# A change to a kernel

A Trainium2 kernel in raw Bass. Each change is traced through the code before it is run; then its result is given, and at the end why.

## The inputs

From the reference program:

~~~python
kernel_name = 'mk_gnn_preln_d1_gnn_r8_38d407'
_drawn_inputs = setup_inputs
def setup_inputs(seed: int=0):
    np.random.seed(seed)
    _w = jnp.asarray
    def _rec_inputs():
        import jax
        import jax.numpy as jnp
        _gk = jax.random.key(seed)
        x = -0.0001006 + 1 * jax.random.normal(jax.random.fold_in(_gk, 1), (6250, 96), jnp.float32)
        _s = jax.random.randint(jax.random.fold_in(_gk, 2), (50000,), 0, 6250, jnp.int32)
        _d = jax.random.randint(jax.random.fold_in(_gk, 3), (50000,), 0, 6250, jnp.int32)
        _loop = jnp.arange(6250, dtype=jnp.int32)
        src = jnp.concatenate([_s, _d, _loop])
        dst = jnp.concatenate([_d, _s, _loop])
        _o = jnp.argsort(dst, stable=True)
        src = src[_o]
        dst = dst[_o]
        edge_attr_96 = 5.93493e-05 + 1.00006 * jax.random.normal(jax.random.fold_in(_gk, 11), (106250, 96), jnp.float32)
        return (x, src, dst, edge_attr_96)
    x, src, dst, edge_attr_96 = _rec_inputs()
    def _L0_gnn_setup():
        import jax, jax.numpy as jnp
        import numpy as np
        N_NODES = 6250
        N_EDGES = 100000
        NIN = 96
        NOUT = 96
        key = jax.random.key(seed)
        ks = jax.random.split(key, 10)
        s = 1.0 / np.sqrt(NIN)
        so = 1.0 / np.sqrt(NOUT)
        return {'x': jax.random.normal(ks[0], (N_NODES, NIN), dtype=jnp.float32), 'edge_index': jax.random.randint(ks[1], (2, N_EDGES), 0, N_NODES, dtype=jnp.int64), 'edge_attr': jax.random.normal(ks[2], (N_EDGES, NIN), dtype=jnp.float32), 'W_edge': jax.random.uniform(ks[3], (NIN, NIN), jnp.float32, -s, s), 'b_edge': jax.random.uniform(ks[4], (NIN,), jnp.float32, -s, s), 'eps': jnp.zeros((), dtype=jnp.float32), 'W1': jax.random.uniform(ks[5], (NOUT, NIN), jnp.float32, -s, s), 'b1': jax.random.uniform(ks[6], (NOUT,), jnp.float32, -s, s), 'W2': jax.random.uniform(ks[7], (NOUT, NOUT), jnp.float32, -so, so), 'b2': jax.random.uniform(ks[8], (NOUT,), jnp.float32, -so, so)}
    _L0_gnn_all = _L0_gnn_setup()
    _L0_gnn_in = {k: v for k, v in _L0_gnn_all.items() if k in ('W_edge', 'b_edge', 'eps', 'W1', 'b1', 'W2', 'b2')}
    del _L0_gnn_all
    return {'x': x, 'src': src, 'dst': dst, 'edge_attr_96': edge_attr_96, 'L0_gnn_W_edge': _L0_gnn_in['W_edge'], 'L0_gnn_b_edge': _L0_gnn_in['b_edge'], 'L0_gnn_eps': _L0_gnn_in['eps'], 'L0_gnn_W1': _L0_gnn_in['W1'], 'L0_gnn_b1': _L0_gnn_in['b1'], 'L0_gnn_W2': _L0_gnn_in['W2'], 'L0_gnn_b2': _L0_gnn_in['b2']}
def setup_inputs(seed=0):
    import zlib
    import numpy as np
    out = dict(_drawn_inputs(seed))
    spreads = {}
    factors = {'L0_gnn_b1': 6.168}
    for name, (base, spread) in spreads.items():
        noise = np.random.default_rng([zlib.crc32(name.encode()), seed]).standard_normal(out[name].shape)
        drawn = base * np.exp(spread * noise) if base else spread * noise
        out[name] = jnp.asarray(drawn.astype(out[name].dtype))
    for name, factor in factors.items():
        out[name] = (out[name] * factor).astype(out[name].dtype)
    return out
~~~

## The kernel

This version passes the check below. Parts that the changes do not touch are left out, as marked.

~~~python
from contextlib import ExitStack
import numpy as np
import concourse.bass as bass
from concourse import mybir
ALU = mybir.AluOpType
ACT = mybir.ActivationFunctionType
F32 = mybir.dt.float32
I32 = mybir.dt.int32
AX = mybir.AxisListType
EDGE_TILE = 128
SIDE_TILES = 10
SIDES = 2
HALF_TILES = 5
WINDOW = 128
BANK = 512
LN_EPS = 1e-5
LAST_SIDES = (8, 5, 2)
SLOTS = 2
NODE_PARTS = 125
NODE_RUN = 5
LN_COLS = 10
LN_PARTS = ((0, 10), (10, 30), (30, 50))
ACT_CHUNKS = 3
RAW_PARTS = ((0, 10), (10, 20))
BASE_COLS = 4
FIRST_BURST = 10
BOUND_ROWS = 96
Z_SPLIT = 320
BASE_FROM = 2
HIDDEN_ONES_AT = 16
def engine_spread(parts):
    whole = parts - parts % 16
    return [(0, whole)] + ([(whole, parts)] if whole < parts else [])
def batch_plan(tiles):
    rest = tiles - SIDES * sum(LAST_SIDES)
    assert rest % (SIDES * SIDE_TILES) == 0
    return [SIDE_TILES] * (rest // (SIDES * SIDE_TILES)) + list(LAST_SIDES)
def gnn_layer(nc, x, edge_t, src_tiles, dst_tiles, dst_rows, w_edge_t, b_edge,
              eps, w1_t, b1, w2_t, b2, out):
    N, D = x.shape
    E = edge_t.shape[1]
    TILES, TAIL = E // EDGE_TILE, E % EDGE_TILE
    plan = batch_plan(TILES)
    BATCHES = len(plan)
    LAST = BATCHES - 1
    side = plan
    tiles_of = [SIDES * m for m in side]
    MOST = max(tiles_of)
    first_tile = [sum(tiles_of[:c]) for c in range(BATCHES)]
    halves = [[(s, t, min(t + HALF_TILES, n)) for s in range(SIDES) for t in range(0, n, HALF_TILES)] for n in side]
    adds_to = [sum(len(h) for h in halves[:c]) for c in range(BATCHES + 1)]
    half_at = [{(s, t0): i for i, (s, t0, _) in enumerate(h)} for h in halves]
    gathers_to = [{(s, t0): sum(t1 - u0 for k in range(c % SLOTS, c + 1, SLOTS) for (u, u0, t1) in halves[k]
                                if (u, u0) == (s, t0)) for (s, t0, _) in halves[c]} for c in range(BATCHES)]
    NP, RUN = NODE_PARTS, NODE_RUN
    BLOCK = NP * RUN
    BLOCKS = N // BLOCK
    COLS = N // NP
    base_steps = [(j, min(j + BASE_COLS, COLS)) for j in range(0, COLS, BASE_COLS)]
    BASES = len(base_steps)
    LN_CHUNKS = COLS // LN_COLS
    z_parts = [(0, Z_SPLIT), (Z_SPLIT, BLOCK)]
    assert sum(tiles_of) == TILES
    assert N == BLOCKS * BLOCK and COLS % LN_COLS == 0 and SIDES * BATCHES <= BOUND_ROWS
    assert BASE_FROM + BASES <= HIDDEN_ONES_AT < BATCHES and Z_SPLIT % NODE_RUN == 0
    assert 0 < TAIL and HALF_TILES * D <= BANK and (RUN - 1) * D + WINDOW <= BANK and BASE_COLS * NP <= BANK
    spread = engine_spread(NP)
    h_table = nc.dram_tensor("h_table", (N, D), F32, kind="Internal").ap()
    with ExitStack() as ctx:
        def sb(name, shape, dt=F32):
            return ctx.enter_context(nc.sbuf_tensor(name, shape, dt))
        def psum(name, shape, dt=F32):
            return ctx.enter_context(nc.psum_tensor(name, shape, dt))
        def sem(name):
            return ctx.enter_context(nc.semaphore(name))
        x_all = sb("x_all", [NP, COLS * D])
        h_all = sb("h_all", [NP, COLS * D])
        hidden = sb("hidden", [D + 1, N])
        stats = sb("stats", [NP, COLS, 6])
        raw_stats = sb("raw_stats", [128, SIDES * SIDE_TILES, 6])
        LN_ALL = COLS + SIDES * SIDE_TILES
# ... lines 82 to 85 left out
        rstd = sb("rstd", [128, LN_ALL])
        shift = sb("shift", [128, LN_ALL])
        eps_col = sb("eps_col", [128, 1])
        acc = sb("acc", [D, N + WINDOW])
        scale_eps = sb("scale_eps", [D, 1])
        scale_one_eps = sb("scale_one_eps", [D, 1])
        w_edge = sb("w_edge", [D + 1, D])
        w1 = sb("w1", [D, D])
        b1_col = sb("b1_col", [D, 1])
# ... lines 95 to 103 left out
        dst_rel = sb("dst_rel", [128, TILES + 1 + MOST])
# ... lines 105 to 112 left out
        edge_ps = [[psum(f"edge_ps{s}{i}", [128, BANK]) for i in range(2)] for s in range(SIDES)]
        prep_ps = [psum(f"prep_ps{s}", [128, BANK]) for s in range(2)]
        agg_ps = psum("agg_ps", [128, BANK])
        const_ps = psum("const_ps", [128, BANK])
# ... lines 117 to 122 left out
        late_weights_in = sem("late_weights_in")
        ident_made = sem("ident_made")
        iota_made = sem("iota_made")
        consts_copied = sem("consts_copied")
        ones_set = sem("ones_set")
        hidden_ones_set = sem("hidden_ones_set")
        dve_step = sem("dve_step")
        var_ready = sem("var_ready")
        std_done = sem("std_done")
        norm_ready = sem("norm_ready")
# ... lines 133 to 142 left out
        base_put = sem("base_put")
        x_again_in = sem("x_again_in")
# ... lines 145 to 153 left out
        relu_done = sem("relu_done")
        select_made = sem("select_made")
        agg_done = sem("agg_done")
        side_summed = sem("side_summed")
        acc_summed = sem("acc_summed")
        offsets_made = sem("offsets_made")
        z_done = sem("z_done")
        mlp_relu_done = sem("mlp_relu_done")
        mlp2_done = sem("mlp2_done")
        result_done = sem("result_done")
        stored = sem("stored")
        x_dram = x.rearrange("(p j) d -> p (j d)", p=NP)
        table_dram = h_table.rearrange("(p j) d -> p (j d)", p=NP)
        x_by_block = x.rearrange("(w p i) d -> p w (i d)", p=NP, i=RUN)
        out_dram = out.rearrange("(w p i) d -> p w (i d)", p=NP, i=RUN)
        x_blocks = h_all[:].rearrange("p (w c) -> p w c", w=BLOCKS)
        hidden_by_run = hidden[0:D, :].rearrange("f (w i p) -> f w p i", p=NP, i=RUN)
        acc_nodes = acc[:, 0:N].rearrange("f (p j) -> f j p", p=NP)
        iota_ps = const_ps[:, 0:WINDOW]
        tail_ps = prep_ps[0][:, 0:D]
        bounds_ps = prep_ps[1][:, 0:2 * BOUND_ROWS]
        z_banks = [[agg_ps, prep_ps[0]], [prep_ps[1], const_ps]]
        def chunk_of(c):
            return slice(c * LN_COLS * D, (c + 1) * LN_COLS * D)
        def edges_of(c):
            return edge_t[:, first_tile[c] * EDGE_TILE:(first_tile[c] + tiles_of[c]) * EDGE_TILE]
        N_WEIGHTS = 2
        N_LATE_WEIGHTS = 5
        block = ctx.enter_context(nc.Block())
        @block.sync
        def _(sp):
            sp.dma_start(src_all[:, 0:tiles_of[0]], src_tiles[:, 0:tiles_of[0]]).then_inc(src_first_in, 16)
            for c in range(LN_CHUNKS):
                for a, b in spread:
                    sp.dma_start(x_all[a:b, chunk_of(c)], x_dram[a:b, chunk_of(c)]).then_inc(x_in[c], 16)
            sp.dma_start(w_edge[0:D, :], w_edge_t).then_inc(weights_in, 16)
            sp.dma_start(w_edge[D:D + 1, :], b_edge.rearrange("(a d) -> a d", a=1)).then_inc(weights_in, 16)
            sp.dma_start(dst_by_row[:], dst_rows).then_inc(dst_rows_in, 16)
            def store_table(c):
                if c < ACT_CHUNKS:
                    sp.wait_ge(h_by_act, c + 1)
                else:
                    sp.wait_ge(h_by_dve, c - ACT_CHUNKS + 1)
                for a, b in spread:
                    sp.dma_start(table_dram[a:b, chunk_of(c)], h_all[a:b, chunk_of(c)]).then_inc(table_stored, 16)
            def load_edges(c):
                n = tiles_of[c] * EDGE_TILE
                sp.dma_start(edge_in[c % SLOTS][0:D, 0:n], edges_of(c)).then_inc(edges_in[c % SLOTS], 16)
            store_table(0)
            load_edges(0)
            store_table(1)
            sp.dma_start(src_all[:, tiles_of[0]:TILES + 1], src_tiles[:, tiles_of[0]:TILES + 1]).then_inc(src_rest_in, 16)
            for c in range(2, LN_CHUNKS):
                store_table(c)
            sp.dma_start(dst_all[:], dst_tiles).then_inc(dst_in, 16)
            sp.dma_start(edge_tail_in[0:D, :], edge_t[:, TILES * EDGE_TILE:E]).then_inc(tail_in, 16)
            load_edges(1)
            sp.dma_start(scale_eps[:], eps.rearrange("(a b) -> a b", a=1).broadcast_to((D, 1))).then_inc(late_weights_in, 16)
            sp.dma_start(w1[:], w1_t).then_inc(late_weights_in, 16)
            sp.dma_start(b1_col[:], b1.rearrange("(d a) -> d a", a=1)).then_inc(late_weights_in, 16)
            sp.dma_start(w2[0:D, 0:D], w2_t).then_inc(late_weights_in, 16)
            sp.dma_start(w2[D:D + 1, 0:D], b2.rearrange("(a d) -> a d", a=1)).then_inc(late_weights_in, 16)
            for c in range(SLOTS, BATCHES):
                sp.wait_ge(edge_done, c - SLOTS + 1)
                load_edges(c)
            sp.wait_ge(table_stored, 16 * len(spread) * LN_CHUNKS)
            sp.wait_ge(base_put, BASES)
            for a, b in spread:
                sp.dma_start(x_blocks[a:b, :, :], x_by_block[a:b, :, :]).then_inc(x_again_in, 16)
            for c in range(BLOCKS):
                sp.wait_ge(result_done, c + 1)
                for a, b in spread:
                    sp.dma_start(out_dram[a:b, c, :], x_blocks[a:b, c, :]).then_inc(stored, 16)
            sp.wait_ge(stored, 16 * BLOCKS * len(spread))
        @block.gpsimd
        def _(pool):
            nc.gpsimd.memset(ident[:], 0.0).then_inc(ident_made, 1)
            pool.wait_ge(ident_made, 1)
            nc.gpsimd.affine_select(out=ident[:], in_=ident[:], compare_op=ALU.not_equal, fill=1.0, base=0,
                                    pattern=[[-1, 128]], channel_multiplier=1).then_inc(ident_made, 1)
            nc.gpsimd.iota(iota_sb[:], [[1, WINDOW]], base=0, channel_multiplier=0,
                           allow_small_or_imprecise_dtypes=True).then_inc(iota_made, 1)
            def gather(table, c, s, t):
                at = (s * SIDE_TILES + t) * D
                tile = first_tile[c] + s * side[c] + t
                nc.gpsimd.indirect_dma_start(
                    out=gathered[c % SLOTS][:, at:at + D], out_offset=None, in_=table,
                    in_offset=bass.IndirectOffsetOnAxis(ap=src_all[:, tile:tile + 1], axis=0),
                ).then_inc(gather_in[c % SLOTS][s][t // HALF_TILES], 16)
            pool.wait_ge(src_first_in, 16)
            first = [(s, t) for s in range(SIDES) for t in range(side[0])]
            for s, t in first[:FIRST_BURST]:
                gather(x, 0, s, t)
            pool.wait_ge(norm_ready, len(LN_PARTS))
            for s, t in first[FIRST_BURST:]:
                gather(x, 0, s, t)
            pool.wait_ge(src_rest_in, 16)
            pool.wait_ge(table_stored, 16 * len(spread) * LN_CHUNKS)
            nc.gpsimd.indirect_dma_start(
                out=tail_gathered[:], out_offset=None, in_=h_table,
                in_offset=bass.IndirectOffsetOnAxis(ap=src_all[0:TAIL, TILES:TILES + 1], axis=0),
            ).then_inc(tail_gather_in, 16)
            for c in range(1, BATCHES):
                for s, t0, t1 in halves[c]:
                    if c >= SLOTS:
                        pool.wait_ge(added, adds_to[c - SLOTS] + half_at[c - SLOTS][(s, t0)] + 1)
                    for t in range(t0, t1):
                        gather(h_table, c, s, t)
        @block.scalar
        def _(act):
            act.wait_ge(iota_made, 1)
            nc.scalar.copy(iota_ps, iota_sb[:]).then_inc(consts_copied, 1)
            def deviation(k):
                cols = slice(*LN_PARTS[k])
                act.wait_ge(var_ready, k + 1)
                nc.scalar.activation(std[0:NP, cols], spread2[0:NP, cols], ACT.Sqrt, bias=eps_col[0:NP, :],
                                     scale=1.0 / D).then_inc(std_done, 1)
            def normalise(c):
                act.wait_ge(norm_ready, [c * LN_COLS < b for _, b in LN_PARTS].index(True) + 1)
                for col in range(c * LN_COLS, (c + 1) * LN_COLS):
                    at = slice(col * D, (col + 1) * D)
                    last = nc.scalar.activation(h_all[:, at], x_all[:, at], ACT.Relu,
                                                bias=shift[0:NP, col:col + 1], scale=rstd[0:NP, col:col + 1])
                last.then_inc(h_by_act, 1)
            deviation(0)
            normalise(0)
            deviation(1)
            normalise(1)
            deviation(2)
            normalise(2)
            for k, (t0, t1) in enumerate(RAW_PARTS):
                cols = slice(COLS + t0, COLS + t1)
                act.wait_ge(raw_var_ready, k + 1)
                nc.scalar.activation(std[:, cols], spread2[:, cols], ACT.Sqrt,
                                     bias=eps_col[:], scale=1.0 / D).then_inc(raw_std_done, 1)
            for c in range(BATCHES):
                for i, (s, t0, t1) in enumerate(halves[c]):
                    act.wait_ge(added, adds_to[c] + i + 1)
                    part = msg[c % 2][:, (s * side[c] + t0) * D:(s * side[c] + t1) * D]
                    nc.scalar.activation(part, part, ACT.Relu).then_inc(relu_done, 1)
                if c == 1:
                    act.wait_ge(tail_added, 1)
                    nc.scalar.activation(msg_tail[:], msg_tail[:], ACT.Relu).then_inc(tail_relu_done, 1)
            act.wait_ge(hidden_ones_set, 1)
            act.wait_ge(late_weights_in, 16 * N_LATE_WEIGHTS)
            for c in range(BLOCKS):
                for i, (n0, n1) in enumerate(z_parts):
                    act.wait_ge(z_done, len(z_parts) * c + i + 1)
                    nc.scalar.activation(hidden_by_run[:, c, n0 // RUN:n1 // RUN, :],
                                         z_banks[c % 2][i][0:D, 0:n1 - n0].rearrange("f (p i) -> f p i", i=RUN),
                                         ACT.Relu, bias=b1_col[:, 0:1]).then_inc(mlp_relu_done, 1)
        @block.tensor
        def _(pe):
            def edge_features(c):
                pe.wait_ge(edges_in[c % SLOTS], 16 * (c // SLOTS + 1))
                for i, (s, t0, t1) in enumerate(halves[c]):
                    if c >= 1:
                        before = half_at[c - 1][(s, t0)]
                        pe.wait_ge(added, adds_to[c - 1] + before + 1)
                    for t in range(t0, t1):
                        tile = s * side[c] + t
                        mm = pe.matmul(edge_ps[s][t0 // HALF_TILES][:, (t - t0) * D:(t - t0 + 1) * D],
                                       edge_in[c % SLOTS][:, tile * EDGE_TILE:(tile + 1) * EDGE_TILE], w_edge[:],
                                       start=True, stop=True)
                mm.then_inc(edge_done, 1)
            pe.wait_ge(ident_made, 2)
            pe.wait_ge(bounds_min_max, 2)
            for k in range(2):
                mm = pe.matmul(bounds_ps[:, k * BOUND_ROWS:(k + 1) * BOUND_ROWS],
                               first_last[:, k:k + 1].broadcast_to((BOUND_ROWS, 128)),
                               ident[0:BOUND_ROWS, 0:BOUND_ROWS], start=True, stop=True)
            mm.then_inc(bounds_spread, 1)
            pe.wait_ge(weights_in, 16 * N_WEIGHTS)
            pe.wait_ge(ones_set, 1)
            pe.wait_ge(tail_in, 16)
            pe.matmul(tail_ps[0:TAIL, :], edge_tail_in[:], w_edge[:], start=True, stop=True).then_inc(tail_edge_done, 1)
            edge_features(0)
            def turn_base(k):
                j0, j1 = base_steps[k]
                if k == 0:
                    pe.wait_ge(h_by_act, ACT_CHUNKS)
                    pe.wait_ge(h_by_dve, LN_CHUNKS - ACT_CHUNKS)
                    pe.wait_ge(tail_added, 1)
                if k >= 2:
                    pe.wait_ge(base_put, k - 1)
                for j in range(j0, j1):
                    mm = pe.transpose(prep_ps[k % 2][0:D, (j - j0) * NP:(j - j0 + 1) * NP],
                                      h_all[:, j * D:(j + 1) * D], ident[0:NP, 0:NP])
                mm.then_inc(h_turned, 1)
            window = pe.alloc_register("pe_window")
            pe.reg_mov(window, 1)
            def sum_windows(c):
                if c == 0:
                    pe.wait_ge(bounds_ready, 2)
                span = pe.value_load(bounds_i[0:1, 2 * BOUND_ROWS + c:2 * BOUND_ROWS + c + 1], min_val=0, max_val=N - 1)
                pe.wait_ge(relu_done, adds_to[c + 1])
                if c == LAST:
                    pe.wait_ge(tail_relu_done, 1)
                with pe.Fori(0, span + 1, WINDOW):
                    this_window = pe.snap(window)
                    pe.wait_ge(select_made, this_window)
                    pe.wait_ge(acc_summed, this_window)
                    for s in range(SIDES):
                        tail = c == LAST and s == SIDES - 1
                        for t in range(side[c]):
                            tile = s * side[c] + t
                            mm = pe.matmul(agg_ps[0:D, s * WINDOW:(s + 1) * WINDOW], msg[c % 2][:, tile * D:(tile + 1) * D],
                                           select[:, tile, :], start=(t == 0), stop=(t == side[c] - 1 and not tail))
                        if tail:
                            mm = pe.matmul(agg_ps[0:D, s * WINDOW:(s + 1) * WINDOW], msg_tail[:],
                                           select[0:TAIL, tiles_of[c], :], start=False, stop=True)
                    mm.then_inc(agg_done, 1)
                    pe.reg_add(window, window, 1)
            for c in range(BATCHES):
                if 0 <= c - BASE_FROM < BASES:
                    turn_base(c - BASE_FROM)
                if c >= 1:
                    sum_windows(c - 1)
                if c + 1 < BATCHES:
                    if c == 0:
                        pe.wait_ge(ones_set, 2)
                    edge_features(c + 1)
            sum_windows(LAST)
            def hidden_sums(c):
                if c >= 2:
                    pe.wait_ge(mlp_relu_done, len(z_parts) * (c - 1))
                for i, (n0, n1) in enumerate(z_parts):
                    pe.matmul(z_banks[c % 2][i][0:D, 0:n1 - n0], w1[:], acc[:, c * BLOCK + n0:c * BLOCK + n1],
                              start=True, stop=True).then_inc(z_done, 1)
            pe.wait_ge(late_weights_in, 16 * N_LATE_WEIGHTS)
            pe.wait_ge(base_put, BASES)
            pe.wait_ge(acc_summed, pe.snap(window))
            hidden_sums(0)
            pe.wait_ge(select_made, pe.snap(window))
            for c in range(BLOCKS):
                if c + 1 < BLOCKS:
                    hidden_sums(c + 1)
                pe.wait_ge(mlp_relu_done, len(z_parts) * (c + 1))
                if c >= 4:
                    pe.wait_ge(result_done, c - 3)
                for i in range(RUN):
                    mm = pe.matmul(edge_ps[c % 2][c // 2 % 2][0:NP, i * D:i * D + WINDOW], hidden[:, (c * RUN + i) * NP:(c * RUN + i + 1) * NP],
                                   w2[:], start=True, stop=True)
                mm.then_inc(mlp2_done, 1)
        @block.vector
        def _(dve):
            steps = [0]
            def ordered(instruction):
                steps[0] += 1
                instruction.then_inc(dve_step, 1)
                dve.wait_ge(dve_step, steps[0])
# ... lines 405 to 408 left out
            nc.vector.memset(edge_tail_in[D:D + 1, :], 1.0).then_inc(ones_set, 1)
            def combine(of, at, count, parts):
                cols = slice(at, at + count)
                nc.vector.tensor_tensor(gap[0:parts, cols], of[:, :, 1], of[:, :, 4], ALU.subtract)
                nc.vector.tensor_tensor(spread2[0:parts, cols], of[:, :, 2], of[:, :, 5], ALU.add)
                ordered(nc.vector.tensor_tensor(mean2[0:parts, cols], of[:, :, 1], of[:, :, 4], ALU.add))
                ordered(nc.vector.tensor_tensor(gap[0:parts, cols], gap[0:parts, cols], gap[0:parts, cols], ALU.mult))
                return nc.vector.scalar_tensor_tensor(spread2[0:parts, cols], gap[0:parts, cols], D / 4.0,
                                                      spread2[0:parts, cols], ALU.mult, ALU.add)
            def scale_and_shift(at, count, parts):
                cols = slice(at, at + count)
                ordered(nc.vector.reciprocal(rstd[0:parts, cols], std[0:parts, cols]))
                return nc.vector.scalar_tensor_tensor(shift[0:parts, cols], mean2[0:parts, cols], -0.5,
                                                      rstd[0:parts, cols], ALU.mult, ALU.mult)
            def chunk_stats(c):
                dve.wait_ge(x_in[c], 16 * len(spread))
                for col in range(c * LN_COLS, (c + 1) * LN_COLS):
                    last = nc.vector.bn_stats(stats[:, col, :], x_all[:, col * D:(col + 1) * D])
                return last
            def part_var(k):
                c0, c1 = LN_PARTS[k]
                combine(stats[:, c0:c1, :], c0, c1 - c0, NP).then_inc(var_ready, 1)
            def part_scale(k):
                c0, c1 = LN_PARTS[k]
                dve.wait_ge(std_done, k + 1)
                return scale_and_shift(c0, c1 - c0, NP)
# ... lines 435 to 457 left out
            def raw_var(k):
                k0, k1 = RAW_PARTS[k]
                for s, t0, t1 in halves[0]:
                    if k0 <= s * SIDE_TILES + t0 < k1:
                        dve.wait_ge(gather_in[0][s][t0 // HALF_TILES], 16 * gathers_to[0][(s, t0)])
                        for n in range(s * SIDE_TILES + t0, s * SIDE_TILES + t1):
                            last = nc.vector.bn_stats(raw_stats[:, n, :], gathered[0][:, n * D:(n + 1) * D])
                ordered(last)
                combine(raw_stats[:, k0:k1, :], COLS + k0, k1 - k0, 128).then_inc(raw_var_ready, 1)
            def raw_normalise(k):
                k0, k1 = RAW_PARTS[k]
                dve.wait_ge(raw_std_done, k + 1)
                ordered(scale_and_shift(COLS + k0, k1 - k0, 128))
                for n in range(k0, k1):
                    tile = gathered[0][:, n * D:(n + 1) * D]
                    col = COLS + n
                    last = nc.vector.tensor_scalar(tile, tile, rstd[:, col:col + 1], shift[:, col:col + 1],
                                                   ALU.mult, ALU.add)
                ordered(last)
                rows = gathered[0][:, k0 * D:k1 * D]
                return nc.vector.tensor_scalar(rows, rows, 0.0, None, ALU.max)
# ... lines 479 to 500 left out
            nc.vector.tensor_scalar(dst_rel[:, TILES:TILES + 1], dst_all[:, TILES:TILES + 1],
                                    bounds_f[:, last_side:last_side + 1], None, ALU.subtract).then_inc(offsets_made, 1)
            def make_select(at, tiles):
                nc.vector.tensor_tensor(
                    select[:, 0:tiles, :],
                    iota_ps.unsqueeze(1).broadcast_to((128, tiles, WINDOW)),
                    dst_rel[:, bass.ds(at, tiles)].unsqueeze(2).broadcast_to((128, tiles, WINDOW)),
                    ALU.is_equal).then_inc(select_made, 1)
            dve.wait_ge(consts_copied, 1)
            dve.wait_ge(offsets_made, 1)
            make_select(0, tiles_of[0])
            raw_var(1)
            nc.vector.memset(acc[:], 0.0).then_inc(acc_summed, 1)
            ordered(raw_normalise(1))
            window = dve.alloc_register("dve_window")
            dve.reg_mov(window, 1)
            over = dve.alloc_register("dve_over")
            below = dve.alloc_register("dve_below")
            node = [dve.alloc_register(f"dve_node{s}") for s in range(SIDES)]
            def add_sums(s, first, at):
                dve.reg_mov(node[s], first + at - N)
                dve.reg_alu(below, node[s], 31, ALU.logical_shift_right)
                dve.reg_mul(node[s], node[s], below)
                dve.reg_add(node[s], node[s], N)
                cols = bass.ds(dve.snap(node[s], min_val=0, max_val=N), WINDOW)
                return nc.vector.tensor_tensor(acc[:, cols], acc[:, cols], agg_ps[0:D, s * WINDOW:(s + 1) * WINDOW],
                                               ALU.add)
            def sum_windows(c):
                firsts = [dve.value_load(bounds_i[0:1, SIDES * c + s:SIDES * c + s + 1], min_val=0, max_val=N - 1)
                          for s in range(SIDES)]
                span = dve.value_load(bounds_i[0:1, 2 * BOUND_ROWS + c:2 * BOUND_ROWS + c + 1], min_val=0, max_val=N - 1)
                at = first_tile[c]
                tiles = tiles_of[c] + (c == LAST)
                step = 0 if c == LAST else tiles
                widest = tiles if c == LAST else max(tiles, tiles_of[c + 1] + (c + 1 == LAST))
                with dve.Fori(0, span + 1, WINDOW) as done:
                    this_window = dve.snap(window)
                    dve.wait_ge(agg_done, this_window)
                    nc.vector.tensor_scalar(dst_rel[:, at:at + tiles], dst_rel[:, at:at + tiles], float(-WINDOW), None,
                                            ALU.add).then_inc(offsets_made, 1)
                    dve.wait_ge(acc_summed, this_window)
                    add_sums(0, firsts[0], done).then_inc(side_summed, 1)
                    if c == LAST:
                        dve.wait_ge(side_summed, this_window)
                        add_sums(1, firsts[1], done).then_inc(acc_summed, 1)
                    dve.reg_mov(over, span - done - WINDOW)
                    dve.reg_alu(over, over, 31, ALU.logical_shift_right)
                    dve.reg_mul(over, over, step)
                    dve.reg_add(over, over, at)
                    dve.wait_ge(offsets_made, this_window + 1)
                    make_select(dve.snap(over, min_val=at, max_val=at + step), widest)
                    if c < LAST:
                        dve.wait_ge(side_summed, this_window)
                        add_sums(1, firsts[1], done).then_inc(acc_summed, 1)
                    dve.reg_add(window, window, 1)
            def put_base(k):
                j0, j1 = base_steps[k]
                if k == 0:
                    dve.wait_ge(late_weights_in, 16 * N_LATE_WEIGHTS)
                    ordered(nc.vector.tensor_scalar(scale_one_eps[:], scale_eps[:], 1.0, None, ALU.add))
                dve.wait_ge(h_turned, k + 1)
                dve.wait_ge(acc_summed, dve.snap(window))
                nc.vector.scalar_tensor_tensor(
                    acc_nodes[:, j0:j1, :], prep_ps[k % 2][0:D, 0:(j1 - j0) * NP].rearrange("f (j p) -> f j p", p=NP),
                    scale_one_eps[:, 0:1], acc_nodes[:, j0:j1, :], ALU.mult, ALU.add).then_inc(base_put, 1)
            for c in range(BATCHES):
                slot = c % SLOTS
                if c == LAST:
                    sum_windows(c - 1)
                dve.wait_ge(edge_done, c + 1)
                for s, t0, t1 in halves[c]:
                    i = t0 // HALF_TILES
# ... lines 573 to 575 left out
                    nc.vector.tensor_tensor(msg[c % 2][:, at * D:at * D + n], edge_ps[s][i][:, 0:n],
                                            gathered[slot][:, to * D:to * D + n], ALU.add).then_inc(added, 1)
                if c == 1:
                    dve.wait_ge(tail_edge_done, 1)
                    dve.wait_ge(tail_gather_in, 16)
                    nc.vector.tensor_tensor(msg_tail[:], tail_ps[0:TAIL, :], tail_gathered[:],
                                            ALU.add).then_inc(tail_added, 1)
                if 1 <= c < LAST:
                    if 0 < c - BASE_FROM <= BASES:
                        dve.wait_ge(base_put, c - BASE_FROM)
                    sum_windows(c - 1)
                if 0 <= c - BASE_FROM < BASES:
                    put_base(c - BASE_FROM)
                if c == HIDDEN_ONES_AT:
                    nc.vector.memset(hidden[D:D + 1, :], 1.0).then_inc(hidden_ones_set, 1)
            sum_windows(LAST)
            dve.wait_ge(x_again_in, 16 * len(spread))
            for c in range(BLOCKS):
                dve.wait_ge(mlp2_done, c + 1)
                nc.vector.tensor_tensor(x_blocks[:, c, :], x_blocks[:, c, :], edge_ps[c % 2][c // 2 % 2][0:NP, 0:RUN * D],
                                        ALU.add).then_inc(result_done, 1)
def kernel(x, src, dst, edge_attr_96, L0_gnn_W_edge, L0_gnn_b_edge, L0_gnn_eps, L0_gnn_W1, L0_gnn_b1, L0_gnn_W2,
           L0_gnn_b2):
# ... lines 599 to 601 left out
    E, D = edge.shape
    plan = batch_plan(E // EDGE_TILE)
    ends = np.cumsum([n for n in plan for _ in range(SIDES)])
    def by_tile(index):
        tiles = -(-E // EDGE_TILE)
        return np.pad(index, (0, tiles * EDGE_TILE - E)).reshape(tiles, EDGE_TILE).T
    def by_side(index):
        rows = [np.resize(part, SIDE_TILES * EDGE_TILE) for part in np.split(index, ends[:-1] * EDGE_TILE)]
        return np.stack(rows + rows[-1:] * (BOUND_ROWS - len(rows)))
# ... lines 611 to 626 left out
    for name, a in laid_out.items():
        a = np.ascontiguousarray(a)
        arrays[f"{name}_dram"] = a
        args[name] = nc.dram_tensor(f"{name}_dram", a.shape, mybir.dt.from_np(a.dtype), kind="ExternalInput").ap()
    out = nc.dram_tensor("out_dram", x.shape, F32, kind="ExternalOutput").ap()
# ... lines 632 to 635 left out
~~~

## The check

Each version is built for the chip and then run in the instruction-level simulator with its race detector on. The run must end, and the outputs must be finite and agree with the reference within bounds. A version can fail by a data race, a semaphore race, a deadlock, NaN or inf, wrong values, a read of memory that it has not written, or a refusal by the build. The simulator fills memory that was never written with NaN and refuses most reads of bytes that still belong to an earlier tile. The race detector takes semaphore waits and drains, with what follows from them, as order. Queue order serves between TensorE's matmuls and transposes, except in the row-tile case below; on another engine it does not order a compute instruction's write after an earlier compute instruction's read, whatever the distance. It also counts as data races, when nothing orders them, two engines on one PSUM bank and 32-partition quadrant, reads included; two matmuls from different row tiles of one tiling mode into one bank and quadrant; and two Pool instructions in which different Q7 cores both read or both write the same 16 partitions, the cores being counted from each operand's start partition. A wait on an engine's compute instruction covers its earlier compute instructions. Most reads of SBUF or PSUM bytes last written under another tensor's name are refused, padding included.

## Change 1, to the kernel above

~~~diff
--- before.py
+++ after.py
@@ -14,20 +14,21 @@
 WINDOW = 128
 BANK = 512
 LN_EPS = 1e-5
-LAST_SIDES = (8, 5, 2)
+LAST_SIDES = (9, 6)
+FOLDED = 2
 SLOTS = 2
 NODE_PARTS = 125
 NODE_RUN = 5
 LN_COLS = 10
 LN_PARTS = ((0, 10), (10, 30), (30, 50))
-ACT_CHUNKS = 3
+ACT_CHUNKS = 4
 RAW_PARTS = ((0, 10), (10, 20))
 BASE_COLS = 4
 FIRST_BURST = 10
 BOUND_ROWS = 96
 Z_SPLIT = 320
 BASE_FROM = 2
-HIDDEN_ONES_AT = 16
+ONES_AT = 16
 def engine_spread(parts):
     whole = parts - parts % 16
     return [(0, whole)] + ([(whole, parts)] if whole < parts else [])
@@ -43,6 +44,7 @@
     plan = batch_plan(TILES)
     BATCHES = len(plan)
     LAST = BATCHES - 1
+    FOLD = BATCHES - FOLDED
     side = plan
     tiles_of = [SIDES * m for m in side]
     MOST = max(tiles_of)
@@ -62,7 +64,7 @@
     z_parts = [(0, Z_SPLIT), (Z_SPLIT, BLOCK)]
     assert sum(tiles_of) == TILES
     assert N == BLOCKS * BLOCK and COLS % LN_COLS == 0 and SIDES * BATCHES <= BOUND_ROWS
-    assert BASE_FROM + BASES <= HIDDEN_ONES_AT < BATCHES and Z_SPLIT % NODE_RUN == 0
+    assert BASE_FROM + BASES <= ONES_AT < FOLD and FOLD == LAST - 1
     assert 0 < TAIL and HALF_TILES * D <= BANK and (RUN - 1) * D + WINDOW <= BANK and BASE_COLS * NP <= BANK
     spread = engine_spread(NP)
     h_table = nc.dram_tensor("h_table", (N, D), F32, kind="Internal").ap()
@@ -75,7 +77,8 @@
             return ctx.enter_context(nc.semaphore(name))
         x_all = sb("x_all", [NP, COLS * D])
         h_all = sb("h_all", [NP, COLS * D])
-        hidden = sb("hidden", [D + 1, N])
+        z_all = sb("z_all", [D, N + WINDOW])
+        agg_sb = sb("agg_sb", [D, SIDES * WINDOW])
         stats = sb("stats", [NP, COLS, 6])
         raw_stats = sb("raw_stats", [128, SIDES * SIDE_TILES, 6])
         LN_ALL = COLS + SIDES * SIDE_TILES
@@ -86,7 +89,7 @@
         rstd = sb("rstd", [128, LN_ALL])
         shift = sb("shift", [128, LN_ALL])
         eps_col = sb("eps_col", [128, 1])
-        acc = sb("acc", [D, N + WINDOW])
+        acc = sb("acc", [D + 1, N + WINDOW])
         scale_eps = sb("scale_eps", [D, 1])
         scale_one_eps = sb("scale_one_eps", [D, 1])
         w_edge = sb("w_edge", [D + 1, D])
@@ -125,7 +128,7 @@
         iota_made = sem("iota_made")
         consts_copied = sem("consts_copied")
         ones_set = sem("ones_set")
-        hidden_ones_set = sem("hidden_ones_set")
+        acc_ones_set = sem("acc_ones_set")
         dve_step = sem("dve_step")
         var_ready = sem("var_ready")
         std_done = sem("std_done")
@@ -157,22 +160,26 @@
         side_summed = sem("side_summed")
         acc_summed = sem("acc_summed")
         offsets_made = sem("offsets_made")
+        agg_copied = sem("agg_copied")
+        fold_done = sem("fold_done")
         z_done = sem("z_done")
+        z_copied = sem("z_copied")
+        z_final = sem("z_final")
         mlp_relu_done = sem("mlp_relu_done")
         mlp2_done = sem("mlp2_done")
         result_done = sem("result_done")
         stored = sem("stored")
         x_dram = x.rearrange("(p j) d -> p (j d)", p=NP)
         table_dram = h_table.rearrange("(p j) d -> p (j d)", p=NP)
-        x_by_block = x.rearrange("(w p i) d -> p w (i d)", p=NP, i=RUN)
-        out_dram = out.rearrange("(w p i) d -> p w (i d)", p=NP, i=RUN)
+        x_by_block = x.rearrange("(w i p) d -> p w i d", p=NP, i=RUN)
+        out_dram = out.rearrange("(w i p) d -> p w i d", p=NP, i=RUN)
         x_blocks = h_all[:].rearrange("p (w c) -> p w c", w=BLOCKS)
-        hidden_by_run = hidden[0:D, :].rearrange("f (w i p) -> f w p i", p=NP, i=RUN)
-        acc_nodes = acc[:, 0:N].rearrange("f (p j) -> f j p", p=NP)
+        x_rows = h_all[:].rearrange("p (w i d) -> p w i d", w=BLOCKS, i=RUN)
+        acc_nodes = acc[0:D, 0:N].rearrange("f (p j) -> f j p", p=NP)
         iota_ps = const_ps[:, 0:WINDOW]
         tail_ps = prep_ps[0][:, 0:D]
         bounds_ps = prep_ps[1][:, 0:2 * BOUND_ROWS]
-        z_banks = [[agg_ps, prep_ps[0]], [prep_ps[1], const_ps]]
+        fold_ps = prep_ps[0][0:D, 0:SIDES * WINDOW]
         def chunk_of(c):
             return slice(c * LN_COLS * D, (c + 1) * LN_COLS * D)
         def edges_of(c):
@@ -219,11 +226,11 @@
             sp.wait_ge(table_stored, 16 * len(spread) * LN_CHUNKS)
             sp.wait_ge(base_put, BASES)
             for a, b in spread:
-                sp.dma_start(x_blocks[a:b, :, :], x_by_block[a:b, :, :]).then_inc(x_again_in, 16)
+                sp.dma_start(x_rows[a:b, :, :, :], x_by_block[a:b, :, :, :]).then_inc(x_again_in, 16)
             for c in range(BLOCKS):
                 sp.wait_ge(result_done, c + 1)
                 for a, b in spread:
-                    sp.dma_start(out_dram[a:b, c, :], x_blocks[a:b, c, :]).then_inc(stored, 16)
+                    sp.dma_start(out_dram[a:b, c, :, :], x_rows[a:b, c, :, :]).then_inc(stored, 16)
             sp.wait_ge(stored, 16 * BLOCKS * len(spread))
         @block.gpsimd
         def _(pool):
@@ -244,7 +251,7 @@
             first = [(s, t) for s in range(SIDES) for t in range(side[0])]
             for s, t in first[:FIRST_BURST]:
                 gather(x, 0, s, t)
-            pool.wait_ge(norm_ready, len(LN_PARTS))
+            pool.wait_ge(norm_ready, 2)
             for s, t in first[FIRST_BURST:]:
                 gather(x, 0, s, t)
             pool.wait_ge(src_rest_in, 16)
@@ -280,13 +287,21 @@
             deviation(1)
             normalise(1)
             deviation(2)
-            normalise(2)
+            for c in range(2, ACT_CHUNKS):
+                normalise(c)
             for k, (t0, t1) in enumerate(RAW_PARTS):
                 cols = slice(COLS + t0, COLS + t1)
                 act.wait_ge(raw_var_ready, k + 1)
                 nc.scalar.activation(std[:, cols], spread2[:, cols], ACT.Sqrt,
                                      bias=eps_col[:], scale=1.0 / D).then_inc(raw_std_done, 1)
             for c in range(BATCHES):
+                if c == FOLD:
+                    for k in range(BLOCKS * len(z_parts)):
+                        n0, n1 = z_parts[k % len(z_parts)]
+                        at = k // len(z_parts) * BLOCK
+                        act.wait_ge(z_done, k + 1)
+                        nc.scalar.copy(z_all[:, at + n0:at + n1],
+                                       prep_ps[k % len(z_parts)][0:D, 0:n1 - n0]).then_inc(z_copied, 1)
                 for i, (s, t0, t1) in enumerate(halves[c]):
                     act.wait_ge(added, adds_to[c] + i + 1)
                     part = msg[c % 2][:, (s * side[c] + t0) * D:(s * side[c] + t1) * D]
@@ -294,14 +309,12 @@
                 if c == 1:
                     act.wait_ge(tail_added, 1)
                     nc.scalar.activation(msg_tail[:], msg_tail[:], ACT.Relu).then_inc(tail_relu_done, 1)
-            act.wait_ge(hidden_ones_set, 1)
             act.wait_ge(late_weights_in, 16 * N_LATE_WEIGHTS)
+            act.wait_ge(z_final, 1)
             for c in range(BLOCKS):
-                for i, (n0, n1) in enumerate(z_parts):
-                    act.wait_ge(z_done, len(z_parts) * c + i + 1)
-                    nc.scalar.activation(hidden_by_run[:, c, n0 // RUN:n1 // RUN, :],
-                                         z_banks[c % 2][i][0:D, 0:n1 - n0].rearrange("f (p i) -> f p i", i=RUN),
-                                         ACT.Relu, bias=b1_col[:, 0:1]).then_inc(mlp_relu_done, 1)
+                nodes = slice(c * BLOCK, (c + 1) * BLOCK)
+                nc.scalar.activation(acc[0:D, nodes], z_all[:, nodes], ACT.Relu,
+                                     bias=b1_col[:, 0:1]).then_inc(mlp_relu_done, 1)
         @block.tensor
         def _(pe):
             def edge_features(c):
@@ -342,13 +355,18 @@
                 mm.then_inc(h_turned, 1)
             window = pe.alloc_register("pe_window")
             pe.reg_mov(window, 1)
+            folds = pe.alloc_register("pe_folds")
+            pe.reg_mov(folds, 1)
             def sum_windows(c):
                 if c == 0:
                     pe.wait_ge(bounds_ready, 2)
                 span = pe.value_load(bounds_i[0:1, 2 * BOUND_ROWS + c:2 * BOUND_ROWS + c + 1], min_val=0, max_val=N - 1)
-                pe.wait_ge(relu_done, adds_to[c + 1])
-                if c == LAST:
+                if c < LAST:
+                    pe.wait_ge(relu_done, adds_to[c + 1])
+                else:
                     pe.wait_ge(tail_relu_done, 1)
+                if c == FOLD:
+                    pe.wait_ge(z_copied, len(z_parts) * BLOCKS)
                 with pe.Fori(0, span + 1, WINDOW):
                     this_window = pe.snap(window)
                     pe.wait_ge(select_made, this_window)
@@ -357,6 +375,8 @@
                         tail = c == LAST and s == SIDES - 1
                         for t in range(side[c]):
                             tile = s * side[c] + t
+                            if c == LAST and (s, t) in half_at[c]:
+                                pe.wait_ge(relu_done, adds_to[c] + half_at[c][(s, t)] + 1)
                             mm = pe.matmul(agg_ps[0:D, s * WINDOW:(s + 1) * WINDOW], msg[c % 2][:, tile * D:(tile + 1) * D],
                                            select[:, tile, :], start=(t == 0), stop=(t == side[c] - 1 and not tail))
                         if tail:
@@ -364,6 +384,20 @@
                                            select[0:TAIL, tiles_of[c], :], start=False, stop=True)
                     mm.then_inc(agg_done, 1)
                     pe.reg_add(window, window, 1)
+                    if c >= FOLD:
+                        pe.wait_ge(agg_copied, pe.snap(folds))
+                        pe.matmul(fold_ps, w1[:], agg_sb[:], start=True, stop=True).then_inc(fold_done, 1)
+                        pe.reg_add(folds, folds, 1)
+            def all_hidden_sums():
+                pe.wait_ge(late_weights_in, 16 * N_LATE_WEIGHTS)
+                pe.wait_ge(acc_summed, pe.snap(window))
+                for k in range(BLOCKS * len(z_parts)):
+                    n0, n1 = z_parts[k % len(z_parts)]
+                    at = k // len(z_parts) * BLOCK
+                    if k >= len(z_parts):
+                        pe.wait_ge(z_copied, k - len(z_parts) + 1)
+                    pe.matmul(prep_ps[k % len(z_parts)][0:D, 0:n1 - n0], w1[:], acc[0:D, at + n0:at + n1],
+                              start=True, stop=True).then_inc(z_done, 1)
             for c in range(BATCHES):
                 if 0 <= c - BASE_FROM < BASES:
                     turn_base(c - BASE_FROM)
@@ -373,26 +407,17 @@
                     if c == 0:
                         pe.wait_ge(ones_set, 2)
                     edge_features(c + 1)
+                if c == FOLD:
+                    all_hidden_sums()
             sum_windows(LAST)
-            def hidden_sums(c):
-                if c >= 2:
-                    pe.wait_ge(mlp_relu_done, len(z_parts) * (c - 1))
-                for i, (n0, n1) in enumerate(z_parts):
-                    pe.matmul(z_banks[c % 2][i][0:D, 0:n1 - n0], w1[:], acc[:, c * BLOCK + n0:c * BLOCK + n1],
-                              start=True, stop=True).then_inc(z_done, 1)
-            pe.wait_ge(late_weights_in, 16 * N_LATE_WEIGHTS)
-            pe.wait_ge(base_put, BASES)
-            pe.wait_ge(acc_summed, pe.snap(window))
-            hidden_sums(0)
-            pe.wait_ge(select_made, pe.snap(window))
+            pe.wait_ge(acc_ones_set, 1)
             for c in range(BLOCKS):
-                if c + 1 < BLOCKS:
-                    hidden_sums(c + 1)
-                pe.wait_ge(mlp_relu_done, len(z_parts) * (c + 1))
+                pe.wait_ge(mlp_relu_done, c + 1)
                 if c >= 4:
                     pe.wait_ge(result_done, c - 3)
                 for i in range(RUN):
-                    mm = pe.matmul(edge_ps[c % 2][c // 2 % 2][0:NP, i * D:i * D + WINDOW], hidden[:, (c * RUN + i) * NP:(c * RUN + i + 1) * NP],
+                    n0 = (c * RUN + i) * NP
+                    mm = pe.matmul(edge_ps[c % 2][c // 2 % 2][0:NP, i * D:i * D + WINDOW], acc[:, n0:n0 + NP],
                                    w2[:], start=True, stop=True)
                 mm.then_inc(mlp2_done, 1)
         @block.vector
@@ -510,21 +535,23 @@
             dve.wait_ge(offsets_made, 1)
             make_select(0, tiles_of[0])
             raw_var(1)
-            nc.vector.memset(acc[:], 0.0).then_inc(acc_summed, 1)
+            nc.vector.memset(acc[0:D, :], 0.0).then_inc(acc_summed, 1)
             ordered(raw_normalise(1))
             window = dve.alloc_register("dve_window")
             dve.reg_mov(window, 1)
+            folds = dve.alloc_register("dve_folds")
+            dve.reg_mov(folds, 1)
             over = dve.alloc_register("dve_over")
             below = dve.alloc_register("dve_below")
             node = [dve.alloc_register(f"dve_node{s}") for s in range(SIDES)]
-            def add_sums(s, first, at):
+            def add_sums(s, first, at, total, sums):
                 dve.reg_mov(node[s], first + at - N)
                 dve.reg_alu(below, node[s], 31, ALU.logical_shift_right)
                 dve.reg_mul(node[s], node[s], below)
                 dve.reg_add(node[s], node[s], N)
                 cols = bass.ds(dve.snap(node[s], min_val=0, max_val=N), WINDOW)
-                return nc.vector.tensor_tensor(acc[:, cols], acc[:, cols], agg_ps[0:D, s * WINDOW:(s + 1) * WINDOW],
-                                               ALU.add)
+                return nc.vector.tensor_tensor(total[0:D, cols], total[0:D, cols],
+                                               sums[0:D, s * WINDOW:(s + 1) * WINDOW], ALU.add)
             def sum_windows(c):
                 firsts = [dve.value_load(bounds_i[0:1, SIDES * c + s:SIDES * c + s + 1], min_val=0, max_val=N - 1)
                           for s in range(SIDES)]
@@ -533,25 +560,43 @@
                 tiles = tiles_of[c] + (c == LAST)
                 step = 0 if c == LAST else tiles
                 widest = tiles if c == LAST else max(tiles, tiles_of[c + 1] + (c + 1 == LAST))
-                with dve.Fori(0, span + 1, WINDOW) as done:
-                    this_window = dve.snap(window)
-                    dve.wait_ge(agg_done, this_window)
-                    nc.vector.tensor_scalar(dst_rel[:, at:at + tiles], dst_rel[:, at:at + tiles], float(-WINDOW), None,
-                                            ALU.add).then_inc(offsets_made, 1)
+                folded = c >= FOLD
+                total, sums = (z_all, prep_ps[0]) if folded else (acc, agg_ps)
+                def add_side_0(done, this_window):
+                    if folded:
+                        dve.wait_ge(fold_done, dve.snap(folds))
+                        dve.reg_add(folds, folds, 1)
                     dve.wait_ge(acc_summed, this_window)
-                    add_sums(0, firsts[0], done).then_inc(side_summed, 1)
-                    if c == LAST:
-                        dve.wait_ge(side_summed, this_window)
-                        add_sums(1, firsts[1], done).then_inc(acc_summed, 1)
+                    add_sums(0, firsts[0], done, total, sums).then_inc(side_summed, 1)
+                def add_side_1(done, this_window):
+                    dve.wait_ge(side_summed, this_window)
+                    add_sums(1, firsts[1], done, total, sums).then_inc(acc_summed, 1)
+                def next_select(done, this_window):
                     dve.reg_mov(over, span - done - WINDOW)
                     dve.reg_alu(over, over, 31, ALU.logical_shift_right)
                     dve.reg_mul(over, over, step)
                     dve.reg_add(over, over, at)
                     dve.wait_ge(offsets_made, this_window + 1)
                     make_select(dve.snap(over, min_val=at, max_val=at + step), widest)
-                    if c < LAST:
-                        dve.wait_ge(side_summed, this_window)
-                        add_sums(1, firsts[1], done).then_inc(acc_summed, 1)
+                with dve.Fori(0, span + 1, WINDOW) as done:
+                    this_window = dve.snap(window)
+                    dve.wait_ge(agg_done, this_window)
+                    if folded:
+                        nc.vector.tensor_copy(agg_sb[:], agg_ps[0:D, 0:SIDES * WINDOW]).then_inc(agg_copied, 1)
+                    nc.vector.tensor_scalar(dst_rel[:, at:at + tiles], dst_rel[:, at:at + tiles], float(-WINDOW), None,
+                                            ALU.add).then_inc(offsets_made, 1)
+                    if c == LAST:
+                        add_side_0(done, this_window)
+                        add_side_1(done, this_window)
+                        next_select(done, this_window)
+                    elif folded:
+                        next_select(done, this_window)
+                        add_side_0(done, this_window)
+                        add_side_1(done, this_window)
+                    else:
+                        add_side_0(done, this_window)
+                        next_select(done, this_window)
+                        add_side_1(done, this_window)
                     dve.reg_add(window, window, 1)
             def put_base(k):
                 j0, j1 = base_steps[k]
@@ -566,6 +611,7 @@
             for c in range(BATCHES):
                 slot = c % SLOTS
                 if c == LAST:
+                    dve.wait_ge(z_copied, len(z_parts) * BLOCKS)
                     sum_windows(c - 1)
                 dve.wait_ge(edge_done, c + 1)
                 for s, t0, t1 in halves[c]:
@@ -586,9 +632,12 @@
                     sum_windows(c - 1)
                 if 0 <= c - BASE_FROM < BASES:
                     put_base(c - BASE_FROM)
-                if c == HIDDEN_ONES_AT:
-                    nc.vector.memset(hidden[D:D + 1, :], 1.0).then_inc(hidden_ones_set, 1)
+                if c == ONES_AT:
+                    nc.vector.memset(z_all[:, N:N + WINDOW], 0.0)
+                    nc.vector.memset(acc[D:D + 1, :], 1.0).then_inc(acc_ones_set, 1)
             sum_windows(LAST)
+            dve.wait_ge(acc_summed, dve.snap(window))
+            nc.vector.memset(eps_col[:], 0.0).then_inc(z_final, 1)
             dve.wait_ge(x_again_in, 16 * len(spread))
             for c in range(BLOCKS):
                 dve.wait_ge(mlp2_done, c + 1)
~~~

### Trace

1. The diff, in order.
- Constants: `LAST_SIDES` (9, 6), `FOLDED` 2, `ACT_CHUNKS` 4, `ONES_AT` 16, plus `FOLD` and the asserts.
- SBUF: `hidden` removed; `z_all` [96, 6378] and `agg_sb` [96, 256] added; `acc` gains row 96.
- Semaphores: `acc_ones_set`, `agg_copied`, `fold_done`, `z_copied`, `z_final`.
- Views: `x_by_block`, `out_dram` and `x_rows` change node order; `z_banks` goes; `fold_ps` lies in `prep_ps[0]`. The SP transfers follow.
- Pool: the `norm_ready` wait becomes 2.
- ACT: one more chunk, 20 copies into `z_all` at `FOLD`, final ReLU from `z_all` into `acc`.
- PE: per-half ReLU waits in the last batch, fold matmul, `all_hidden_sums`, output matmuls from `acc`.
- DVE: `agg_sb` copy, reordered loop body, `z_copied` wait, memsets of the pad, the ones row and `eps_col`.

2. Plan arithmetic. 106250 edges give `TILES` = 830 and `TAIL` = 10. 830 − 2·15 = 800, which is 40 batches of 20. `BATCHES` = 42, `LAST` = 41, `FOLD` = 40. `SIDES * BATCHES` = 84 ≤ 96. `BASES` = 13, so 2 + 13 = 15 ≤ 16 < 40. All asserts hold. First tiles of batches 40 and 41 are 800 and 818; 818 + 12 = 830.

3. Do the half keys exist across batches? Batch 40 has (0,0),(0,5),(1,0),(1,5) and batch 41, with side 6, has the same four keys. `half_at[c - 1][(s, t0)]` and the Pool's `half_at[c - SLOTS]` resolve. The select widths also hold: batch 40's `widest` is max(18, 13) = 18, starting at most at 818, so it reads `dst_rel` up to column 836 of 851. The old plan also reached 836, from 826 with width 10, so those padding columns already have a writer.

4. The new ACT chunk. For c = 3 `normalise` searches 30 < 10, 30 < 30, 30 < 50 and waits `norm_ready` ≥ 3; `deviation(2)` precedes it on ACT, so DVE's `part_scale(2)` can run. `store_table(3)` waits `h_by_act` ≥ 4, chunk 4 waits `h_by_dve` ≥ 1, and `turn_base` waits 4 and 1. The DVE lines that normalise the remaining chunk are left out; no printed line contradicts the constant. The Pool wait of 2 only paces gathers from the input `x` into fresh `gathered[0]` columns; their indices are covered by `src_first_in`.

5. Can the queues deadlock at c = 40? DVE adds batch 40 and then runs `sum_windows(39)`. PE runs `sum_windows(39)`, needing ReLUs of batch 39 which ACT does before its `FOLD` block, then `edge_features(41)`, needing the batch 40 adds already made, then `all_hidden_sums`, needing `acc_summed` from batch 39. ACT sits at `act.wait_ge(z_done, k + 1)`, which only PE feeds. It finishes the 20 copies and then does batch 40's ReLUs. DVE at c = 41 waits `z_copied` ≥ 20, then runs `sum_windows(40)`, whose `agg_done` comes after those ReLUs. Every wait has a producer that is not behind it.

6. `all_hidden_sums` by hand. k = 0 writes `prep_ps[0]` (320 columns), k = 1 writes `prep_ps[1]` (305 columns). k = 2 waits `z_copied` ≥ 1, the copy of k = 0; k = 10 waits 9, the copy of k = 8; k = 19 waits 18, the copy of k = 17. PE and ACT are therefore always in different banks. Earlier DVE reads of both banks (tail, bounds, `put_base`) precede the instruction behind `pe.wait_ge(acc_summed, pe.snap(window))`, and that wait also covers `put_base`'s writes of `acc`.

7. First fold window. PE has waited `z_copied` ≥ 20, so `prep_ps[0]` is free. It sums into `agg_ps` and signals `agg_done`. DVE copies `agg_ps[0:D, 0:256]` to `agg_sb` and signals `agg_copied` = 1. PE waits for 1, multiplies and signals `fold_done` = 1. DVE builds the next select and waits `fold_done` ≥ 1 with `folds` = 1. Both counters then become 2. The select rewrite follows `agg_done`, so PE has finished reading it.

8. Could PE's next window overwrite something DVE still reads? `pe.wait_ge(acc_summed, this_window)` at the loop top needs the previous `add_side_1`, DVE's last reader of `prep_ps[0]`, with the `agg_ps` copy before it. In the other direction, the next write of `agg_sb` follows DVE's `fold_done` wait, so the fold matmul has read it. In-place `dst_rel` updates follow `agg_done`, which follows `select_made`; the earlier select read is ordered.

9. Is `z_all` written everywhere before it is read? Columns 0 to 6249 come from 20 ACT copies (10 blocks of 320 + 305), awaited by DVE. The clipped add can touch 6250 to 6377, zeroed by `nc.vector.memset(z_all[:, N:N + WINDOW], 0.0)` at c = 16; the later `acc_summed` waits cover that memset. Side 1 waits `side_summed` ≥ this_window, so overlapping column ranges do not race.

10. Last batch on PE. With `relu_done` no longer awaited up front, tiles (0,0),(0,5),(1,0),(1,5) wait `adds_to[41]` + 1 to + 4. The loop starts at 0 with end `span + 1` ≥ 1, so all four waits run at least once. Tile 1 of a half is covered by tile 0's wait, and tile 5 is the second half alone. This also frees all four `edge_ps` banks for the output matmuls, since each ReLU waited `added`.

11. Does the final ReLU race? DVE waits the last `acc_summed`, then the `eps_col` memset raises `z_final`. ACT's earlier reads of `eps_col` were awaited through `std_done` and `raw_std_done`. ACT's overwrite of `acc[0:D]` follows its `z_done` ≥ 20 wait, so PE has finished reading `acc`, and `z_final` covers DVE's earlier accesses. PE waits `mlp_relu_done` ≥ c + 1 per block and `acc_ones_set` for row 96, while `w2` was awaited in `all_hidden_sums`. Block 4 reuses block 0's bank behind `result_done` ≥ 1; block 9 waits for 6, block 5's result.

12. Values. W1 is linear, so W1·acc after batches 0–39 plus W1·(window sums of 40 and 41) equals the old pre-bias z; `b1_col` is added once. Node order: block c, run i, partition p is node 625c + 125i + p. The output matmul reads `acc[:, n0:n0 + NP]` with n0 = (5c + i)·125, matching `(w i p) d`; `x_rows` puts run i at column 96i, which `x_blocks` adds. Is the four-dimensional transfer legal? Partition stays dim 0 and the last dim is contiguous; w and i merge at a uniform step of 125 rows. About 350 runs of 384 B per engine is far below 65,535.

13. Operands and space. Fold output is 256 columns in one bank, K = 96, both inputs in SBUF; `acc[D:D + 1]` starts at partition 96. Net growth is about 1.5 KiB; the large tensors that can be sized come to roughly 170 KiB of the 208 KiB the Trainium skill calls usable in its SBUF page.

14. Weighing. No fault appears in the printed lines. The riskiest new access is the shared `prep_ps[0]`, passing from ACT's copies to the fold matmul to DVE's adds; `pe.wait_ge(z_copied, len(z_parts) * BLOCKS)`, DVE's `fold_done` wait and the loop-top `acc_summed` wait close it. Residual doubt lies in the left-out chunk and bounds code and the builder's handling of the four-dimensional transfer. The forecast is a pass.

Verdict before the run: it passes the check (chance of passing: 86 in 100).

### Result

The version passed the check.

## Why change 1 passed

A near version deadlocked:

~~~text
DeadlockException: Deadlock detected!
simulate(): machine quiescent with 56 timeline(s) still parked — deadlock:
  core 0 I-279: parked on SemWait { wait: SyncWait { sync_type: semaphore, id: 122, ant_name: Some("table_stored"), wait_mode: sem_ge_imm, wait_value: Some(160), wait_reg: None }, receive_overhead_ns: 8 }
  core 0 I-2917: parked on SemWait { wait: SyncWait { sync_type: semaphore, id: 123, ant_name: Some("raw_var_ready"), wait_mode: sem_ge_imm, wait_value: Some(2), wait_reg: None }, receive_overhead_ns: 8 }
[cut]
~~~

From that version to this one:

~~~diff
--- before.py
+++ after.py
@@ -288,5 +288,6 @@
             normalise(1)
             deviation(2)
-            normalise(2)
+            for c in range(2, ACT_CHUNKS):
+                normalise(c)
             for k, (t0, t1) in enumerate(RAW_PARTS):
                 cols = slice(COLS + t0, COLS + t1)
@@ -633,4 +634,5 @@
                     put_base(c - BASE_FROM)
                 if c == ONES_AT:
+                    nc.vector.memset(z_all[:, N:N + WINDOW], 0.0)
                     nc.vector.memset(acc[D:D + 1, :], 1.0).then_inc(acc_ones_set, 1)
             sum_windows(LAST)
~~~

The easiest place to break was the chunk count. `ACT_CHUNKS = 4` makes `store_table` wait `h_by_act` up to 4 for chunk 3, and `turn_base` waits for the same 4. Each `normalise(c)` raises `h_by_act` once. `for c in range(2, ACT_CHUNKS):` runs chunks 2 and 3, so the count reaches 4.

The near version ran only `normalise(2)` there and stopped at 3. SP then stays in `store_table(3)`. At most chunks 0 to 2 are stored, giving 16·2·3 = 96 on `table_stored`, while the message shows a wait parked at 160 = 16·2·5. The wait on `raw_var_ready` for 2 is likely the same stall. SP issues `sp.dma_start(dst_all[:], dst_tiles)` only after all stores, and DVE reads `dst_all` before `raw_var(1)`. The exact DVE wait is left out. The rule, that a wait needs enough increments, comes from the code and is confirmed by the message.

The second differing line, `nc.vector.memset(z_all[:, N:N + WINDOW], 0.0)`, does not explain that deadlock. It initialises columns 6250 to 6377, which a clipped add can read. Its removal alone was not run. The new `prep_ps[0]` handover is held by the `z_copied` wait for 20, `fold_done` and the loop-top `acc_summed` wait.

The trace in hindsight. The forecast was right. Step 4 decided it: it matched four ACT increments to the waits of `store_table` and `turn_base`. Step 9 closed the new pad with its memset, and steps 5 to 8 closed the fold. 

Step 3's writer for the padding columns, step 4's DVE chunk and step 13's total of roughly 170 KiB rested partly on left-out lines. The pass settles, for this check, the remaining chunk and bounds code, the space and the builder's acceptance of the four-dimensional transfer. It says nothing about a chip.

To carry over. When a constant moves work from one engine to another, count the increments the producing engine really makes against every wait built from that constant. When an accumulator moves to a new buffer, also check that its overrun columns are initialised.
